# A change to a kernel

A Trainium2 kernel in raw Bass. Each change is traced through the code before it is run; then its result is given, and at the end why.

## The inputs

From the reference program:

~~~python
kernel_name = 'mk_prb_d4_jaxref_r8_e63c30'
~~~

The reference program's inputs, by name, type and shape:

~~~text
L0_attn_x: float32 [4, 1024, 128]
L0_attn_W: float32 [128, 128]
L0_attn_bias: float32 [128]
L0_ffn_W_r: float32 [128, 128]
L0_ffn_W_k: float32 [128, 128]
L0_ffn_W_v: float32 [128, 128]
L0_ffn_mu_r: float32 [128]
L0_ffn_mu_k: float32 [128]
L1_attn_qkv: float32 [128, 3, 16, 64]
L1_attn_out_w: float32 [16, 64, 128]
L1_attn_rpe_bias: float32 [16, 256]
L1_ffn_gate_w: float32 [128, 8]
L1_ffn_gate_b: float32 [8]
L1_ffn_w1: float32 [8, 128, 512]
L1_ffn_b1: float32 [8, 512]
L1_ffn_w2: float32 [8, 512, 128]
L1_ffn_b2: float32 [8, 128]
L1_ffn_ln_g: float32 [128]
L1_ffn_ln_b: float32 [128]
L2_attn_Wq: float32 [128, 128]
L2_attn_Wk: float32 [128, 128]
L2_attn_Wv: float32 [128, 128]
L2_attn_Wo: float32 [128, 128]
L2_ffn_router_w: float32 [128, 8]
L2_ffn_router_b: float32 [8]
L2_ffn_w1: float32 [8, 128, 512]
L2_ffn_b1: float32 [8, 512]
L2_ffn_w2: float32 [8, 512, 128]
L2_ffn_b2: float32 [8, 128]
L2_ffn_ow1: float32 [128, 512]
L2_ffn_ob1: float32 [512]
L2_ffn_ow2: float32 [512, 128]
L2_ffn_ob2: float32 [128]
L3_attn_conv_w: float32 [128, 1, 3]
L3_attn_maa_x: float32 [128]
L3_attn_maa_w: float32 [128]
L3_attn_maa_k: float32 [128]
L3_attn_maa_v: float32 [128]
L3_attn_maa_r: float32 [128]
L3_attn_maa_g: float32 [128]
L3_attn_maa_w1: float32 [128, 160]
L3_attn_maa_w2: float32 [5, 32, 128]
L3_attn_time_decay: float32 [128]
L3_attn_decay_w1: float32 [128, 64]
L3_attn_decay_w2: float32 [64, 128]
L3_attn_Wr: float32 [128, 128]
L3_attn_Wk: float32 [128, 128]
L3_attn_Wv: float32 [128, 128]
L3_attn_Wg: float32 [128, 128]
L3_attn_Wo: float32 [128, 128]
L3_attn_ln_w: float32 [128]
L3_attn_ln_b: float32 [128]
L3_attn_gate_w: float32 [128, 128]
L3_attn_gate_b: float32 [128]
L3_ffn_W_r: float32 [128, 128]
L3_ffn_W_k: float32 [128, 128]
L3_ffn_W_v: float32 [128, 128]
L3_ffn_mu_r: float32 [128]
L3_ffn_mu_k: float32 [128]
~~~

## The kernel

This version passes the check below. Parts that the changes do not touch are left out, as marked.

~~~python
import concourse.bass as bass
from concourse import mybir
from contextlib import ExitStack
import numpy as np
F32 = mybir.dt.float32
BF16 = mybir.dt.bfloat16
U32 = mybir.dt.uint32
I32 = mybir.dt.int32
ALU = mybir.AluOpType
ACT = mybir.ActivationFunctionType
AX = mybir.AxisListType
P = 128
B, T = 4, 1024
N = B * T
NT = N // P
TT = T // P
CH = 512
CT = CH // P
# ... lines 19 to 23 left out
    def sb(self, name, shape, dt=F32):
        return self.ctx.enter_context(self.nc.sbuf_tensor(f"{self.tag}_{name}", shape, dt))
    def ps(self, name, shape=(P, CH), dt=F32):
        return self.ctx.enter_context(self.nc.psum_tensor(f"{self.tag}_{name}", list(shape), dt))
    def sem(self, name):
        s = self.nc.alloc_semaphore(f"{self.tag}_{name}")
        self.sems.append(s)
        return s
# ... lines 32 to 35 left out
def load_columns(sp, sem, dst, src, lo=0, hi=None):
    hi = hi or src.shape[1]
# ... lines 38 to 42 left out
    ph = Phase(nc, "init")
# ... lines 44 to 66 left out
def layernorm(nc, G, tag, loads=None):
    ph = Phase(nc, tag)
    X, XNT = G["X"], G["XNT"]
    stats = ph.sb("stats", [P, NT, 6])
    mean = ph.sb("mean", [P, NT])
    half = ph.sb("half", [P, NT])
# ... lines 73 to 77 left out
    XR = G["XR"]
# ... lines 79 to 130 left out
def channel_mix(nc, G, tag, wr, wk, wv, mu_r, mu_k, attn=None):
    ph = Phase(nc, tag)
    X, XNT = G["X"], G["XNT"]
# ... lines 134 to 148 left out
        ph.sem(n) for n in names)
    with nc.Block() as block:
        @block.vector
        def _(dve):
# ... lines 153 to 157 left out
            with dve.Fori(0, B) as b:
# ... lines 159 to 177 left out
                for h in range(2):
                    c = b * 2 + h
                    dve.wait_ge(tr_done, c + 1)
                    xv = X[:, bass.ds(b * TT + h * CT, CT), :]
# ... lines 182 to 194 left out
        def _(pe):
# ... lines 196 to 199 left out
            pe.sem_inc(x_done, 2)
            with pe.Fori(0, B) as b:
# ... lines 202 to 210 left out
                for h in range(2):
                    c = b * 2 + h
                    pe.wait_ge(k2_done, c + 1)
                    pe.matmul(psr[h][:, :], wv, k2[:, h, :], start=True, stop=True).then_inc(v_done, 1)
# ... lines 215 to 221 left out
def tables(nc, G, rpe, slopes, tab1, qstack, ktail):
    ph = Phase(nc, "tab")
    K = P - 1
# ... lines 225 to 232 left out
    made, scanned, filled, cut, stored = (ph.sem(n) for n in ("made", "scanned", "filled", "cut", "stored"))
    with nc.Block() as block:
        @block.gpsimd
        def _(pool):
# ... lines 237 to 241 left out
            pool.memset(t1[:, 0:K], -30000.0).then_inc(made, 1)
        @block.vector
        def _(dve):
            dve.wait_ge(made, 1)
            dve.tensor_tensor_scan(t1[:, K:K + S], rpe, zero[:, 0:S], 0.0, ALU.add, ALU.add).then_inc(scanned, 1)
            dve.tensor_scalar(t2[:, :], dist[:, :], slopes, None, ALU.mult).then_inc(cut, 1)
            dve.wait_ge(scanned, 1)
            dve.tensor_scalar(t1[:, K + S:K + T], zero[:, S:T], t1[:, K + S - 1:K + S], None,
                              ALU.add).then_inc(filled, 1)
            dve.wait_ge(cut, 1)
            dve.tensor_copy(tail[:, 3, :], t2[:, :]).then_inc(cut, 1)
            dve.wait_ge(cut, 2)
            dve.tensor_tensor(rest[:, :], t2[:, :], tail[:, 3, :], ALU.subtract).then_inc(cut, 1)
            dve.wait_ge(cut, 3)
            dve.tensor_copy(tail[:, 4, :], rest[:, :]).then_inc(cut, 1)
            dve.wait_ge(cut, 4)
            dve.tensor_tensor(tail[:, 5, :], rest[:, :], tail[:, 4, :], ALU.subtract).then_inc(filled, 1)
        @block.sync
        def _(sp):
            sp.wait_ge(filled, 2)
            sp.dma_start(tab1, t1[:, :]).then_inc(stored, 16)
            for b in range(B):
                sp.dma_start(qstack[b * H:(b + 1) * H, 72:78, :], qtail[:, :, :]).then_inc(stored, 16)
                sp.dma_start(ktail[b * H:(b + 1) * H, :, :], tail[:, :, :]).then_inc(stored, 16)
            sp.wait_ge(stored, 16 * (1 + 2 * B))
# ... lines 267 to 295 stand in the diff
    rsum, rinv = ph.sb("rsum", [P, U]), ph.sb("rinv", [P, U])
    pS = [ph.ps(f"S{i}") for i in range(NB)]
# ... lines 298 to 458 stand in the diff
                for t in range(CT):
# ... lines 460 to 526 stand in the diff
        def _(act):
            def project_v(p, s, half):
# ... lines 529 to 656 stand in the diff
    ph.end()
def alibi_split(nc, G, wq, wk, wv, V9, qstack, kparts, scale):
    ph = Phase(nc, "a2s")
    XNT = G["XNT"]
    QF, KF, RQ, RK, vT = (ph.sb(n, [P, T]) for n in ("QF", "KF", "RQ", "RK", "vT"))
    parts = ph.sb("parts", [P, 2, 3, T], BF16)
    pQ, pK, pV, pW = (ph.ps(n, (P, T)) for n in ("Q", "K", "V", "W"))
    q_ps, k_ps, v_ps, f_sb, k_sb, v_sb, w_ps, w_sb = (
        ph.sem(n) for n in ("qps", "kps", "vps", "fsb", "ksb", "vsb", "wps", "wsb"))
    high, rest, stored, ones_set, passed = (ph.sem(n) for n in ("high", "rest", "stored", "onesset", "passed"))
    HU = V9.shape[2]
    STORES = 16 * 12
    QR, KR = qstack.shape[1], kparts.shape[1]
    with nc.Block() as block:
        @block.tensor
        def _(pe):
            with pe.Fori(0, B) as b:
                for ps, w, done in ((pQ, wq, q_ps), (pK, wk, k_ps), (pV, wv, v_ps)):
                    if ps is pQ:
                        pe.wait_ge(rest, b * 6 + 6)
                    for half in range(2):
                        ins = pe.matmul(ps[:, half * CH:(half + 1) * CH], w,
                                        XNT[:, b, 1 + half * CH:1 + (half + 1) * CH], start=True, stop=True)
                    ins.then_inc(done, 1)
                pe.wait_ge(v_sb, b + 1)
                pe.wait_ge(w_sb, b + 1)
                for j in range(TT):
# ... lines 684 to 686 left out
        def _(act):
            with act.Fori(0, B) as b:
                act.wait_ge(q_ps, b + 1)
                act.activation(QF[:, :], pQ[:, :], ACT.Copy, scale=scale).then_inc(f_sb, 1)
                act.wait_ge(k_ps, b + 1)
                act.copy(KF[:, :], pK[:, :]).then_inc(f_sb, 1)
                act.wait_ge(stored, (b + 1) * STORES)
                act.wait_ge(f_sb, b * 2 + 1)
                act.copy(parts[:, 0, 0, :], QF[:, :]).then_inc(high, 1)
                act.wait_ge(f_sb, b * 2 + 2)
                act.copy(parts[:, 1, 0, :], KF[:, :]).then_inc(high, 1)
                act.wait_ge(v_ps, b + 1)
                act.copy(vT[:, :], pV[:, :]).then_inc(v_sb, 1)
        @block.vector
        def _(dve):
            dve.sem_inc(rest, 6)
            dve.sem_inc(w_sb, 1)
            with dve.Fori(0, B) as b:
                for s, F, R in ((0, QF, RQ), (1, KF, RK)):
                    dve.wait_ge(high, b * 2 + s + 1)
                    dve.tensor_tensor(R[:, :], F[:, :], parts[:, s, 0, :], ALU.subtract).then_inc(rest, 1)
                    dve.wait_ge(rest, b * 6 + s * 3 + 7)
                    dve.tensor_copy(parts[:, s, 1, :], R[:, :]).then_inc(rest, 1)
                    dve.wait_ge(rest, b * 6 + s * 3 + 8)
                    dve.tensor_tensor(parts[:, s, 2, :], R[:, :], parts[:, s, 1, :], ALU.subtract).then_inc(rest, 1)
                dve.wait_ge(w_ps, b + 1)
                for h in range(2):
                    for g in range(4):
                        src = pW[:, h * CH:(h + 1) * CH].rearrange("p (t g u d) -> p g u t d", t=CT, g=4, u=HU)
# ... lines 716 to 723 left out
        def _(sp):
            sp.sem_inc(stored, STORES)
            with sp.Fori(0, B) as b:
                for a in range(3):
                    if a == 0:
                        sp.wait_ge(high, b * 2 + 1)
                    else:
                        sp.wait_ge(rest, b * 6 + 7 + a)
                    for c in range(3):
                        dst = bass.AP(qstack.tensor, (b * 16 * QR + a * 24 + c * 8) * T, [[QR * T, 16], [T, 8], [1, T]])
                        sp.dma_start(dst, parts[:, 0, a, :]).then_inc(stored, 16)
# ... lines 735 to 743 left out
def alibi_attention(nc, G, V9, qstack, kparts, ktail):
    ph = Phase(nc, "a2")
    HU = V9.shape[2]
    IT = V9.shape[1]
    MR = 72
    mix = G["XR"][:, :, :].rearrange("p a b -> p (a b)").rearrange("p (i t c) -> p i t c", i=IT, t=TT)
    QS = [ph.sb(f"QS{u}", [P, T], BF16) for u in range(HU)]
    KS = [ph.sb(f"KS{u}", [P, T], BF16) for u in range(HU)]
    identb, maskq, maskk = (ph.sb(n, [P, P], BF16) for n in ("identb", "maskq", "maskk"))
    Vg = ph.sb("Vg", [P, HU, TT, 32])
    NP = 4
    PT = ph.sb("PT", [P, NP, CH])
# ... lines 756 to 759 left out
    rinv = ph.sb("rinv", [P, 2, CT, HU])
    pS = [ph.ps(f"S{i}") for i in range(2)]
    pE = [ph.ps(f"E{i}") for i in range(2)]
    pO = [ph.ps(f"O{i}") for i in range(2)]
# ... lines 764 to 766 left out
    U = len(sunits)
    HELD = 3
    zeroed, consts = ph.sem("zeroed"), ph.sem("consts")
# ... lines 770 to 772 left out
    s_ps, s_max, m_all, m_ps, m_sb, m_part, m_row = (
        ph.sem(n) for n in ("sps", "smax", "mall", "mps", "msb", "mpart", "mrow"))
    e_ps, e_sb, weighed, v_sb = (ph.sem(n) for n in ("eps", "esb", "weighed", "vsb"))
    passed, passed_pe = ph.sem("passed"), ph.sem("passedpe")
    o_sb, t_ps, r_inv, t_used = (ph.sem(n) for n in ("osb", "tps", "rinvs", "tused"))
    def loops(eng, body):
        with eng.Fori(0, IT - 1) as it:
            body(it, False)
        body(IT - 1, True)
    with nc.Block() as block:
        @block.gpsimd
        def _(pool):
# ... lines 785 to 788 left out
            pool.tensor_copy(identb[:, :], G["ident"][:, :]).then_inc(consts, 1)
# ... lines 790 to 796 left out
            def values(it, u):
                pool.tensor_copy(Vg[:, u, :, 0:9], V9[:, bass.ds(it, 1), u, :, :]
                                 .rearrange("p o t d -> p (o t) d")).then_inc(v_sb, 1)
            def split(h, s):
                pool.wait_ge(m_sb, h + 1)
                pool.sem_inc(passed, 1)
                pool.tensor_copy(mrow[:, s, 0, :], minus[:, :]).then_inc(m_part, 1)
                pool.wait_ge(m_part, h * 3 + 1)
                pool.tensor_tensor(res[:, :], minus[:, :], mrow[:, s, 0, :], ALU.subtract).then_inc(m_part, 1)
                pool.wait_ge(m_part, h * 3 + 2)
                pool.sem_inc(passed, 1)
                pool.tensor_copy(mrow[:, s, 1, :], res[:, :]).then_inc(m_part, 1)
                pool.wait_ge(m_part, h * 3 + 3)
                pool.tensor_tensor(mrow[:, s, 2, :], res[:, :], mrow[:, s, 1, :], ALU.subtract).then_inc(m_row, 1)
# ... lines 811 to 823 left out
        def _(sp):
            def load(it, u):
                h = it * HU + u
                sp.dma_start(QS[u][0:MR + 6, :], bass.AP(qstack.tensor, h * (MR + 6) * T, [[T, MR + 6], [1, T]]))\
                  .then_inc(stack_in[u], 16)
                sp.dma_start(KS[u][0:MR, :], bass.AP(kparts.tensor, h * 24 * T, [[0, 3], [T, 24], [1, T]]))\
                  .then_inc(stack_in[u], 16)
                sp.dma_start(KS[u][MR:MR + 6, :], bass.AP(ktail.tensor, h * 6 * T, [[T, 6], [1, T]]))\
                  .then_inc(stack_in[u], 16)
# ... lines 833 to 937 left out
            def body(it, last):
                for u in range(HU):
                    for n, (c, j) in enumerate(eunits):
                        at = (it * HU + u) * U + n
                        off = max(0, j * P - c * CH)
                        act.wait_ge(e_ps, at + 1)
                        act.wait_ge(weighed, at + 1)
                        act.activation(PT[:, n % NP, off:CH], pE[n % 2][:, off:CH], ACT.Exp).then_inc(e_sb, 1)
                        if n == (1 if u == 0 else 0) and not (last and u == HU - 1):
                            rows(it * HU + u + 1)
# ... lines 948 to 965 left out
            def normalise(it, c):
                v = pX[1 - c][:, :].rearrange("p (t u d) -> p t u d", t=CT, u=HU)
                dve.wait_ge(t_ps, 2 * it + c + 1)
                dve.reciprocal(rinv[:, c, :, :], v[:, :, :, 8]).then_inc(r_inv, 1)
                dve.wait_ge(r_inv, 2 * it + c + 1)
                out = (mix[:, it, c * CT:(c + 1) * CT, :] if isinstance(it, int) else
                       mix[:, bass.ds(it, 1), c * CT:(c + 1) * CT, :].rearrange("p o t c -> p (o t) c"))
                dve.tensor_tensor(out.rearrange("p t (u d) -> p t u d", u=HU), v[:, :, :, 0:8],
                                  rinv[:, c, :, :].unsqueeze(3).to_broadcast([P, CT, HU, 8]), ALU.mult).then_inc(t_used, 1)
            def body(it, last):
                for u in range(HU):
                    h = it * HU + u
                    ahead = not (last and u + 2 >= HU)
                    for k in range(U):
                        if ahead:
                            maximum(h + 2, u % 2, k)
                        if u == HU - 1 and k == 6:
                            empty(it, 0, CT)
                        if u == HU - 1 and k == U - HELD:
                            empty(it, 1, U)
                    if ahead:
                        join(h + 2, u % 2)
                for c in range(2):
                    normalise(it, c)
# ... lines 990 to 996 left out
    ph = Phase(nc, "a2o")
    X = G["X"]
    mix = G["XR"][:, :, :].rearrange("p a b -> p (a b)").rearrange("p (i t c) -> p i t c", i=4 * B, t=TT)
    rows = ph.sb("rows", [P, 2, CT, 4, 32])
    mT = ph.sb("mT", [P, 2, CH])
    pT = [ph.ps(f"T{i}") for i in range(2)]
    pY = [ph.ps(f"Y{i}") for i in range(2)]
    r_sb, t_ps, t_sb, y_ps, y_sb = (ph.sem(n) for n in ("rsb", "tps", "tsb", "yps", "ysb"))
    chunks = NT // CT
# ... lines 1006 to 1008 left out
            def turn(c):
                if c >= 2:
                    pe.wait_ge(t_sb, c - 1)
                pe.wait_ge(r_sb, c + 1)
                for j in range(CT):
                    ins = pe.transpose(pT[c % 2][:, j * P:(j + 1) * P],
                                       rows[:, c % 2, j, :, :].rearrange("p g d -> p (g d)"), G["ident"][:, :])
                ins.then_inc(t_ps, 1)
# ... lines 1017 to 1051 left out
    ph = Phase(nc, tag)
    X, XNT = G["X"], G["XNT"]
# ... lines 1054 to 1067 left out
    on = ph.sb("on", [P, CT, P])
    pU = [ph.ps(f"U{i}") for i in range(3)]
    pY = [ph.ps(f"Y{i}") for i in range(2)]
    pR = ph.ps("R")
# ... lines 1072 to 1218 left out
    ph = Phase(nc, tag)
    X, XNT, XR = G["X"], G["XNT"], G["XR"]
# ... lines 1221 to 1229 left out
        ph.sb(n, [P, NT]) for n in ("eid", "rank", "valid", "inval", "spare", "slot", "scf", "gaf", "tmp"))
# ... lines 1231 to 1243 left out
    const, zeroed, scattered, loaded, stored, ob_in = (
        ph.sem(n) for n in ("const", "zeroed", "scattered", "loaded", "stored", "obin"))
# ... lines 1246 to 1248 left out
        ph.sem(n) for n in ("slots", "btps", "btsb", "up", "actup", "down", "actdown", "ytps", "ytsb", "valid"))
# ... lines 1250 to 1432 left out
def wkv(nc, G, tag, w):
    ph = Phase(nc, tag)
    X, XNT = G["X"], G["XNT"]
    HK = 8
    GN_EPS = 1e-5 * 64
    dx, x5, t5a, xa, xb = (ph.sb(n, [P, T]) for n in ("dx", "x5", "t5a", "xa", "xb"))
# ... lines 1439 to 1442 left out
    Sb = ph.sb("Sb", [P, 2, T + 1])
# ... lines 1444 to 1451 left out
    def loops(eng, body):
        with eng.Fori(0, B - 1) as b:
            body(b, False)
        body(B - 1, True)
# ... lines 1456 to 1459 left out
    with nc.Block() as block:
# ... lines 1461 to 1561 left out
        def _(act):
# ... lines 1563 to 1569 left out
            def body(b, last):
# ... lines 1571 to 1594 left out
        def _(dve):
# ... lines 1596 to 1610 left out
            def body(b, last):
# ... lines 1612 to 1657 left out
                step("g2", dve.tensor_scalar(xb[:, :], xa[:, :], w["ln_w"], w["ln_b"], ALU.mult, ALU.add))
                step("gn", dve.tensor_tensor(xa[:, :], xb[:, :], g[:, :], ALU.mult))
                dve.wait_ge(S("o_ps"), b + 1)
                xv = X[:, bass.ds(b * TT, TT), :]
# ... lines 1662 to 1665 left out
    ph = Phase(nc, "fin")
# ... lines 1667 to 1673 left out
def pack(inputs):
    a = {k: np.asarray(v) for k, v in inputs.items()}
    cols, at = [[], [], []], {}
# ... lines 1677 to 1680 left out
        at[name] = (part, sum(c.shape[1] for c in cols[part]), m.shape[1])
# ... lines 1682 to 1715 left out
    w2 = a["L3_attn_maa_w2"]
# ... lines 1717 to 1725 left out
    rows = np.stack([a["L1_ffn_ln_g"], a["L1_ffn_ln_b"], a["L2_ffn_ob2"]])
    return [np.ascontiguousarray(np.concatenate(c, 1)) for c in cols] + [np.ascontiguousarray(rows)], at
def build(nc, x, wts, rows, out, at, stages="0f1g23h"):
    with ExitStack() as ctx:
        def sb(name, shape, dt=F32):
            return ctx.enter_context(nc.sbuf_tensor(name, shape, dt))
        G = dict(X=sb("X", [P, NT, P]), XNT=sb("XNT", [P, B, TP]), XR=sb("XR", [P, NT, P]),
                 WA=sb("WA", [P, max(wts[0].shape[1], wts[2].shape[1])]), ident=sb("ident", [P, P]),
# ... lines 1734 to 1736 left out
        G["WB"] = inner.enter_context(nc.sbuf_tensor("WB", [P, wts[1].shape[1]], F32))
        def w(name, rows=P):
            part, lo, n = at[name]
            return (G["WA"], G["WB"], G["WA"])[part][0:rows, lo:lo + n]
        constants(nc, G, wts, at["rpe"][1])
        if "0" in stages:
            layernorm(nc, G, "n0")
            channel_mix(nc, G, "l0", w("L0W_r"), w("L0W_k"), w("L0W_v"), w("L0mu_r"), w("L0mu_k"), (w("W0"), w("b0")))
        layernorm(nc, G, "n1", lambda sp: sp.wait_ge(G["in1"], G["in1_n"]))
        tab1 = nc.dram_tensor("tab1", [16, P - 1 + T], F32).ap()
        qstack = nc.dram_tensor("qstack", [B * 16, 78, T], BF16).ap()
        ktail = nc.dram_tensor("ktail", [B * 16, 6, T], BF16).ap()
        tables(nc, G, w("rpe", 16), w("slopes", 16), tab1, qstack, ktail)
# ... lines 1750 to 1756 stand in the diff
            ybuf = nc.dram_tensor("slot_out", [8 * 160 + 1, P], F32).ap()
            moe_capacity(nc, G, "f2", w("rw"), w("rb", 8), w("x1"), w("xb1"), w("x2"), w("xb2"), w("ow1"), w("ob1"),
                         w("ow2"), rows, buf, ybuf)
        if "2" in stages:
            kparts = nc.dram_tensor("kparts", [B * 16, 24, T], BF16).ap()
            with nc.sbuf_tensor("V9", [P, 4 * B, 4, TT, 9], F32) as V9:
                alibi_split(nc, G, w("L2q"), w("L2k"), w("L2v"), V9, qstack, kparts, 8 ** -0.5)
                alibi_attention(nc, G, V9, qstack, kparts, ktail)
                alibi_out(nc, G, w("L2o"))
        inner.close()
        in3 = nc.alloc_semaphore("in3")
        layernorm(nc, G, "n3", lambda sp: sp.wait_ge(in3, load_columns(sp, in3, G["WA"], wts[2])))
        if "3" in stages:
            names = ("conv_w maa_x maa_w maa_k maa_v maa_r maa_g time_decay ln_w ln_b gate_b maa_w1 maa_w2 decay_w1 decay_w2 "
                     "Wr Wk Wg Wo gate_w Wv8 mean8 pick").split()
# ... lines 1772 to 1777 left out
def kernel(**inputs):
# ... lines 1779 to 1781 left out
    packed, at = pack(inputs)
# ... lines 1783 to 1789 left out
~~~

## The check

Each version is built for the chip and then run in the instruction-level simulator with its race detector on. The run must end, and the outputs must be finite and agree with the reference within bounds. A version can fail by a data race, a semaphore race, a deadlock, NaN or inf, wrong values, a read of memory that it has not written, or a refusal by the build. The simulator fills memory that was never written with NaN and refuses most reads of bytes that still belong to an earlier tile.

## Change 1, to the kernel above

~~~diff
--- before.py
+++ after.py
@@ -267,29 +267,27 @@
     ph.end()
 def attention(nc, G, wq_all, wk_all, wv_all, wo_all, tab, scale, w1, w2):
     ph = Phase(nc, "a1")
-    X, XNT = G["X"], G["XNT"]
+    X, XNT, XR = G["X"], G["XNT"], G["XR"]
     HG = 2
     D = P // HG
-    NG = wq_all.shape[1] // P
+    NG = 8
     IT = NG * B
     U = HG * TT
     K = P - 1
-    units = [(u, i) for u in range(HG) for i in range(TT)]
-    chunks = [(n, c) for n, (u, i) in enumerate(units) for c in range(i // CT + 1)]
+    chunks = [(i, c, u) for i in range(TT) for c in range(i // CT + 1) for u in range(HG)]
+    turns = [(i, u, c) for i in range(TT) for u in range(HG) for c in range(i // CT + 1)]
     R = len(chunks)
-    last = {n: k for k, (n, c) in enumerate(chunks)}
-    joined = [n for n, (u, i) in enumerate(units) if i >= CT]
+    chunk_at = {key: k for k, key in enumerate(chunks)}
+    turn_at = {key: k for k, key in enumerate(turns)}
+    JOIN = HG * (TT - CT)
+    HALF = R // 2
     NB = 3
     wq, wk, wv, wo = ph.sb("wq", [P, P]), ph.sb("wk", [P, P]), ph.sb("wv", [P, P]), ph.sb("wo", [P, P])
-    tb = ph.sb("tb", [P, HG, T])
-    xb = ph.sb("xb", [P, T])
-    Qf, Kf = ph.sb("Qf", [P, T]), ph.sb("Kf", [P, T])
-    parts = [ph.sb(f"parts{n}", [P, 3, T], BF16) for n in "qk"]
-    QS = [ph.sb(f"QS{s}", [P, HG, 2, T], BF16) for s in range(2)]
-    KS = ph.sb("KS", [P, HG, 3, T], BF16)
-    NPB = 4
-    Pb = G["XR"][:, :, :].rearrange("p (s k) d -> p s (k d)", s=NPB)
-    Sb, PT = w1.rearrange("p (n s t) -> p n s t", n=2, s=2)[:, 0], w1.rearrange("p (n s t) -> p n s t", n=2, s=2)[:, 1]
+    tb = ph.sb("tb", [P, 2, HG, T])
+    Qf, Kf = ph.sb("Qf", [P, 2, T]), ph.sb("Kf", [P, 2, T])
+    PT = ph.sb("PT", [P, 4, T])
+    S_low = w1.rearrange("p (n t) -> p n t", n=4)
+    S_high = XR[:, :, :].rearrange("p (n k) d -> p n (k d)", n=4)
     V = [w2[:, s * T:(s + 1) * T].rearrange("p (j d) -> p j d", j=TT) for s in range(2)]
     mU = [w2[:, (2 + s) * T:(3 + s) * T] for s in range(2)]
     nmax, half_max = ph.sb("nmax", [P, U]), ph.sb("halfmax", [P, 2, U])
@@ -298,161 +296,104 @@
     pT = [ph.ps(f"T{i}") for i in range(2)]
     pO = [ph.ps(f"O{i}") for i in range(2)]
     pP = ph.ps("P")
-    zeroed, w_ok, x_ok, wo_ok, cut, passed = (ph.sem(n) for n in ("zeroed", "wok", "xok", "wook", "cut", "passed"))
-    stack_a, stack_b = ph.sem("stacka"), ph.sem("stackb")
-    LA, LB, LQ = 16 * 14, 16 * 6, 16 * 8
-    tb_in, tb_ok = [ph.sem(f"tbin{u}") for u in range(HG)], [ph.sem(f"tbok{u}") for u in range(HG)]
+    zeroed, w_ok, wv_ok, wo_ok = (ph.sem(n) for n in ("zeroed", "wok", "wvok", "wook"))
+    tb_in = [ph.sem(f"tbin{s}") for s in range(2)]
     q_ps, k_ps, v_ps, q_sb, k_sb, v_sb = (ph.sem(n) for n in ("qps", "kps", "vps", "qsb", "ksb", "vsb"))
-    s_ps, s_sb, m_ok, p_sb, t_ps, t_sb_a, t_sb_d = (
-        ph.sem(n) for n in ("sps", "ssb", "mok", "psb", "tps", "tsba", "tsbd"))
-    pv_ps, o_sb, y_ps, x_sb, r_inv, n_sb = (ph.sem(n) for n in ("pvps", "osb", "yps", "xsb", "rinvs", "nsb"))
-    passed_dve, passed_pe, high = ph.sem("passeddve"), ph.sem("passedpe"), ph.sem("high")
-    on_act = [n % 3 != 1 for n, c in chunks]
-    acts = [k for k in range(R) if on_act[k]]
-    dves = [k for k in range(R) if not on_act[k]]
-    OUT = {6: 0, 7: 1}
-    EARLY = {14: 4}
-    LATE = {0: 0, 1: 1, 2: 2, 3: 3, 15: 5}
-    HIGHS = {3: 0, 5: 1}
-    TAKE = EARLY | {n + 1: j for n, j in LATE.items()}
-    def copied(k):
-        return (t_sb_a, len(acts), acts.index(k) + 1) if on_act[k] else (t_sb_d, len(dves), dves.index(k) + 1)
+    s_ps, s_sb, m_ok, p_sb, r_inv, n_sb = (ph.sem(n) for n in ("sps", "ssb", "mok", "psb", "rinvs", "nsb"))
+    passed_dve, passed_pool = ph.sem("passeddve"), ph.sem("passedpool")
+    t_ps, t_sb_a, t_sb_d, pv_ps, o_sb, y_ps, x_sb = (
+        ph.sem(n) for n in ("tps", "tsba", "tsbd", "pvps", "osb", "yps", "xsb"))
+    PROJECT = {0: 0, 1: 1, 2: 2, 3: 3, 6: 4}
+    OUT = {4: 0, 5: 1}
     def length(i):
         return (i + 1) * P
-    def span(n, c):
-        return c * CH, min((c + 1) * CH, length(units[n][1]))
-    def place(it, n):
-        return it + n // U, n % U
+    def span(i, c):
+        return c * CH, min((c + 1) * CH, length(i))
+    def soft(i, u):
+        return (S_low, S_high)[i % 4 // 2][:, i % 2 * HG + u, 0:length(i)]
+    def ahead(it, b, i):
+        return it + i // TT, (b + i // TT) % B, i % TT
     def loops(eng, body):
-        with eng.Fori(0, NG) as g:
-            with eng.Fori(0, B // 2) as h:
-                body(g * B + h * 2, 0, 3 - h * 2, h * 2 + 1)
-                body(g * B + h * 2 + 1, 1, h * 2, 2 - h * 2)
+        with eng.Fori(0, NG // 2) as g2:
+            for gp in range(2):
+                for b in range(B):
+                    body(g2, gp, b)
+    def number(g2, gp, b):
+        return g2 * (2 * B) + (gp * B + b)
     with nc.Block() as block:
         @block.sync
         def _(sp):
-            def load(g, u):
-                src = bass.AP(tab.tensor, (g * HG + u) * (K + T), [[1, P], [1, T]])
-                sp.dma_start(tb[:, u, :], src).then_inc(tb_in[u], 16)
-            def stack(p, s, bias):
-                sp.wait_ge(cut, p * 6 + 9)
+            def load(g, s):
                 for u in range(HG):
-                    rows = slice(u * D, (u + 1) * D)
-                    for n, (lo, hi) in enumerate(((0, 1), (0, 2))):
-                        sp.dma_start(QS[s][0:D, u, n, :], parts[0][rows, lo, :]).then_inc(stack_a, 16)
-                        sp.dma_start(QS[s][D:P, u, n, :], parts[0][rows, hi, :]).then_inc(stack_a, 16)
-                sp.wait_ge(cut, p * 6 + 12)
-                for u, done in ((0, stack_a), (1, stack_b)):
-                    sp.wait_ge(s_ps, p * R + R // HG * (u + 1))
-                    rows = slice(u * D, (u + 1) * D)
-                    for n, (lo, hi) in enumerate(((0, 0), (1, 1), (2, 0))):
-                        sp.dma_start(KS[0:D, u, n, :], parts[1][rows, lo, :]).then_inc(done, 16)
-                        sp.dma_start(KS[D:P, u, n, :], parts[1][rows, hi, :]).then_inc(done, 16)
-                    bias(u)
-            def group(g, end):
-                def bias(u):
-                    sp.wait_ge(s_sb, NB + (g * B + B - 1) * R + R // HG * (u + 1))
-                    load(g + 1, u)
-                for b in range(1, B + 1):
-                    stack(g * B + b, b % 2, bias if b == B and not end else lambda u: None)
-                if not end:
-                    for u in range(HG):
-                        sp.wait_ge(tb_in[u], g * 16 + 32)
-                        sp.sem_inc(tb_ok[u], B)
-            for u in range(HG):
-                load(0, u)
-            for u in range(HG):
-                sp.wait_ge(tb_in[u], 16)
-                sp.sem_inc(tb_ok[u], B)
-            stack(0, 0, lambda u: None)
-            with sp.Fori(0, NG - 1) as g:
-                group(g, False)
-            sp.sem_inc(tb_ok[0], B)
-            group(NG - 1, True)
-            sp.wait_ge(stack_a, LA * (IT + 2))
-            sp.wait_ge(stack_b, LB * (IT + 2))
+                    src = bass.AP(tab.tensor, (g * HG + u) * (K + T), [[1, P], [1, T]])
+                    sp.dma_start(tb[:, s, u, :], src).then_inc(tb_in[s], 16)
+            for s in range(2):
+                load(s, s)
+            with sp.Fori(0, NG // 2 - 1) as g2:
+                for gp in range(2):
+                    sp.wait_ge(s_sb, (number(g2, gp, 0) + B) * R + NB)
+                    load(g2 * 2 + (gp + 2), gp)
+            for s in range(2):
+                sp.wait_ge(tb_in[s], 16 * NG)
+            sp.sem_inc(tb_in[0], 32)
         @block.gpsimd
         def _(pool):
-            def weights(g):
-                pool.tensor_copy(wq[:, :], wq_all[:, bass.ds(g * P, P)])
-                pool.tensor_copy(wk[:, :], wk_all[:, bass.ds(g * P, P)]).then_inc(w_ok, B)
-            def sequence(b):
-                pool.tensor_copy(xb[:, :], XNT[:, b, 1:1 + T]).then_inc(x_ok, 1)
-            def split(p, F, n):
-                at = p * 6 + n * 3 + 6
-                pool.wait_ge(high, 2 * p + n + 1)
-                pool.tensor_tensor(F[:, :], F[:, :], parts[n][:, 0, :], ALU.subtract).then_inc(cut, 1)
-                pool.wait_ge(cut, at + 1)
-                pool.sem_inc(passed, 1)
-                pool.tensor_copy(parts[n][:, 1, :], F[:, :]).then_inc(cut, 1)
-                pool.wait_ge(cut, at + 2)
-                pool.tensor_tensor(parts[n][:, 2, :], F[:, :], parts[n][:, 1, :], ALU.subtract).then_inc(cut, 1)
-            def splits(p):
-                split(p, Qf, 0)
-                split(p, Kf, 1)
-            def group(g, end):
-                for b in range(1, B + 1):
-                    p = g * B + b
-                    pool.wait_ge(v_ps, p * 2)
-                    pool.sem_inc(passed, 1)
-                    if b == B and not end:
-                        pool.tensor_copy(wv[:, :], wv_all[:, bass.ds((g + 1) * P, P)])
-                    sequence(b % B)
-                    splits(p)
-                    if b == 1:
-                        pool.wait_ge(y_ps, (g * B + 1) * 2)
-                        pool.sem_inc(passed, 1)
-                        pool.tensor_copy(wo[:, :], wo_all[:, bass.ds(g * P, P)]).then_inc(wo_ok, B)
-                    if b == B - 1 and not end:
-                        weights(g + 1)
+            def normalise(it, i):
+                at, _, i0 = ahead(it, 0, i)
+                pool.wait_ge(r_inv, at * TT + i0 + 1)
+                pool.sem_inc(passed_pool, 1)
+                for u in range(HG):
+                    n = i0 * HG + u
+                    pool.tensor_scalar(soft(i0, u), soft(i0, u), rinv[:, n:n + 1], 1.0, ALU.mult,
+                                       ALU.mult).then_inc(n_sb, 1)
             pool.memset(wo[:, :], 0.0)
             pool.memset(mU[1], 0.0).then_inc(zeroed, 1)
-            pool.wait_ge(zeroed, 1)
-            pool.sem_inc(wo_ok, 1)
-            pool.sem_inc(stack_a, LA)
-            pool.sem_inc(stack_b, LB)
-            pool.sem_inc(cut, 6)
-            weights(0)
-            pool.tensor_copy(wv[:, :], wv_all[:, 0:P])
-            sequence(0)
-            splits(0)
-            with pool.Fori(0, NG - 1) as g:
-                group(g, False)
-            pool.sem_inc(w_ok, B)
-            group(NG - 1, True)
+            pool.tensor_copy(wq[:, :], wq_all[:, 0:P])
+            pool.tensor_copy(wk[:, :], wk_all[:, 0:P]).then_inc(w_ok, 1)
+            pool.tensor_copy(wv[:, :], wv_all[:, 0:P]).then_inc(wv_ok, 1)
+            normalise(0, 0)
+            def body(g2, gp, b):
+                it = number(g2, gp, b)
+                g = g2 * 2 + gp
+                for i in range(TT):
+                    normalise(it, i + 1)
+                    if b == 2 and i == 5:
+                        pool.wait_ge(k_ps, it * 2 + 4)
+                        pool.tensor_copy(wq[:, :], wq_all[:, bass.ds((g + 1) * P, P)])
+                        pool.tensor_copy(wk[:, :], wk_all[:, bass.ds((g + 1) * P, P)]).then_inc(w_ok, 1)
+                    if b == 3 and i == 1:
+                        pool.wait_ge(v_ps, it * 2 + 2)
+                        pool.tensor_copy(wv[:, :], wv_all[:, bass.ds((g + 1) * P, P)]).then_inc(wv_ok, 1)
+                    if b == 0 and i == 6:
+                        pool.wait_ge(y_ps, it * 2 + 2)
+                        pool.tensor_copy(wo[:, :], wo_all[:, bass.ds(g * P, P)]).then_inc(wo_ok, 1)
+            loops(pool, body)
         @block.tensor
         def _(pe):
             def project(p, b, job):
                 kind, half = divmod(job, 2)
                 if kind < 2:
-                    if job == 0:
-                        pe.wait_ge(w_ok, p + 1)
-                        pe.wait_ge(v_sb, 2 * p + 2)
-                    else:
-                        pe.wait_ge(k_sb if job == 3 else q_sb, 2 * p + (1 if half else 2))
-                    pe.sem_inc(passed_pe, 1)
                     pe.matmul(pP[:, :], (wq, wk)[kind][:, :], XNT[:, b, 1 + half * CH:1 + (half + 1) * CH],
                               start=True, stop=True).then_inc((q_ps, k_ps)[kind], 1)
                 else:
-                    if half:
-                        pe.wait_ge(v_sb, 2 * p + 3)
-                    else:
-                        pe.wait_ge(x_ok, p + 1)
-                        if isinstance(p, int) and p == 0:
-                            pe.wait_ge(k_sb, 2)
-                        else:
-                            pe.wait_ge(x_sb, 2 * p)
                     for t in range(CT):
                         i = half * CT + t
-                        ins = pe.matmul(pP[:, t * P:(t + 1) * P], xb[:, i * P:(i + 1) * P], wv[:, :], start=True, stop=True)
+                        ins = pe.matmul(pP[:, t * P:(t + 1) * P], XNT[:, b, 1 + i * P:1 + (i + 1) * P], wv[:, :],
+                                        start=True, stop=True)
                     ins.then_inc(v_ps, 1)
+            def evacuated(it, job):
+                if job == 0:
+                    pe.wait_ge(v_sb, it * 2 + 2)
+                elif job in (1, 2):
+                    pe.wait_ge(q_sb, it * 2 + 2 + job)
+                elif job == 3:
+                    pe.wait_ge(k_sb, it * 2 + 3)
+                elif job == 4:
+                    pe.wait_ge(x_sb, it * 2 + 2)
+                else:
+                    pe.wait_ge(v_sb, it * 2 + 3)
             def output(it, s, j):
                 if j == 0:
-                    if isinstance(it, int) and it == IT:
-                        pe.wait_ge(v_sb, it * 2 + 4)
-                    else:
-                        pe.wait_ge(k_sb, it * 2 + 4)
-                    pe.wait_ge(wo_ok, it + 1)
                     pe.wait_ge(o_sb, it * 2 + 2)
                 else:
                     pe.wait_ge(x_sb, it * 2 + 1)
@@ -460,67 +401,87 @@
                     ins = pe.matmul(pP[:, t * P:(t + 1) * P], mU[1 - s][:, (j * CT + t) * P:(j * CT + t + 1) * P], wo[:, :],
                                     start=True, stop=True)
                 ins.then_inc(y_ps, 1)
-            def scores(it, n, s):
-                at, n0 = place(it, n)
-                s = (s + n // U) % 2
-                u, i = units[n0]
-                if n0 == 0:
-                    pe.wait_ge(stack_a, LA * at + 2 * LA)
-                if n0 == TT:
-                    pe.wait_ge(stack_b, LB * at + 2 * LB)
-                for k, (m, c) in enumerate(chunks):
-                    if m == n0:
-                        lo, hi = span(m, c)
-                        pe.wait_ge(s_sb, at * R + k + 1)
-                        for m3, q in enumerate((0, 0, 1)):
-                            ins = pe.matmul(pS[k % NB][:, 0:hi - lo], QS[s][:, u, q, i * P:(i + 1) * P],
-                                            KS[:, u, m3, lo:hi], start=(m3 == 0), stop=(m3 == 2))
-                        ins.then_inc(s_ps, 1)
-            def transposes(it, n):
-                pe.wait_ge(n_sb, it * U + n + 1)
-                for k, (m, c) in enumerate(chunks):
-                    if m == n:
-                        sem, per, nth = copied((k - 2) % R)
-                        pe.wait_ge(sem, it * per + nth + (per if k >= 2 else 0))
-                        lo, hi = span(n, c)
-                        for j in range(lo // P, hi // P):
-                            ins = pe.transpose(pT[k % 2][:, j * P - lo:(j + 1) * P - lo], Pb[:, n % NPB, j * P:(j + 1) * P],
-                                               G["ident"][:, :])
-                        ins.then_inc(t_ps, 1)
-            def values(it, n, s):
-                u, i = units[n]
-                sem, per, nth = copied(last[n])
-                pe.wait_ge(sem, it * per + nth + per)
-                if n == 0:
-                    pe.wait_ge(v_sb, it * 2 + 4)
-                if n in (0, CT):
-                    pe.wait_ge(o_sb, it * 2 + n // CT + 1)
+            def scores(it, b, i, c):
+                at, b0, i0 = ahead(it, b, i)
+                if (i0, c, 0) not in chunk_at:
+                    return
+                if i0 == 0:
+                    pe.wait_ge(q_sb, at * 2 + 2)
+                    pe.wait_ge(k_sb, at * 2 + 2)
+                lo, hi = span(i0, c)
+                for u in range(HG):
+                    k = chunk_at[i0, c, u]
+                    half = slice(u * D, (u + 1) * D)
+                    pe.wait_ge(s_sb, at * R + k + 1)
+                    pe.matmul(pS[k % NB][:, 0:hi - lo], Qf[half, b0 % 2, i0 * P:(i0 + 1) * P], Kf[half, b0 % 2, lo:hi],
+                              start=True, stop=True).then_inc(s_ps, 1)
+            def turn(it, i, u):
+                pe.wait_ge(n_sb, it * U + i * HG + u + 1)
+                for c in range(i // CT + 1):
+                    k = turn_at[i, u, c]
+                    pe.wait_ge((t_sb_a, t_sb_d)[k % 2], it * HALF + k // 2 + 1)
+                    lo, hi = span(i, c)
+                    for j in range(lo // P, hi // P):
+                        ins = pe.transpose(pT[k % 2][:, j * P - lo:(j + 1) * P - lo], soft(i, u)[:, j * P:(j + 1) * P],
+                                           G["ident"][:, :])
+                    ins.then_inc(t_ps, 1)
+            def values(it, s, i):
+                done = turn_at[i, HG - 1, i // CT] + 1
+                pe.wait_ge(t_sb_a, it * HALF + (done + 1) // 2 + 1)
+                pe.wait_ge(t_sb_d, it * HALF + done // 2 + 1)
+                if i == 0:
+                    pe.wait_ge(v_sb, it * 2 + 2)
+                if i in (0, CT):
+                    pe.wait_ge(o_sb, it * 2 + i // CT + 1)
                 for j in range(i + 1):
-                    ins = pe.matmul(pO[i // CT][u * D:(u + 1) * D, i % CT * P:(i % CT + 1) * P],
-                                    V[s][:, j, u * D:(u + 1) * D], PT[:, n % 2, j * P:(j + 1) * P],
-                                    start=(j == 0), stop=(j == i))
+                    for u in range(HG):
+                        half = slice(u * D, (u + 1) * D)
+                        ins = pe.matmul(pO[i // CT][half, i % CT * P:(i % CT + 1) * P], V[s][:, j, half],
+                                        PT[:, i % 2 * HG + u, j * P:(j + 1) * P], start=(j == 0), stop=(j == i))
                 ins.then_inc(pv_ps, 1)
-            def body(it, s, b_before, b_after):
-                for n in range(U):
-                    scores(it, n + 2, s)
-                    if n in OUT:
-                        output(it, s, OUT[n])
-                    if n in EARLY:
-                        project(it + 1, b_after, EARLY[n])
-                    transposes(it, n)
-                    if n >= 1:
-                        values(it, n - 1, s)
-                    if n in LATE:
-                        project(it + 1, b_after, LATE[n])
-                values(it, U - 1, s)
-            pe.sem_inc(s_ps, R)
-            pe.sem_inc(t_ps, R)
+            def body(g2, gp, b):
+                it = number(g2, gp, b)
+                g = g2 * 2 + gp
+                s = b % 2
+                after = (b + 1) % B
+                for i in range(TT):
+                    scores(it, b, i + 2, 0)
+                    if i in PROJECT:
+                        if b == B - 1 and PROJECT[i] == 0:
+                            pe.wait_ge(w_ok, g + 2)
+                        if b == B - 1 and PROJECT[i] == 4:
+                            pe.wait_ge(wv_ok, g + 2)
+                        evacuated(it, PROJECT[i])
+                        project(it + 1, after, PROJECT[i])
+                    if i in OUT:
+                        if OUT[i] == 0:
+                            pe.wait_ge(k_sb, it * 2 + 4)
+                        if b == 1 and OUT[i] == 0:
+                            pe.wait_ge(wo_ok, g + 1)
+                        output(it, s, OUT[i])
+                    turn(it, i, 0)
+                    scores(it, b, i + 2, 1)
+                    turn(it, i, 1)
+                    if i >= 1:
+                        values(it, s, i - 1)
+                evacuated(it, 5)
+                project(it + 1, after, 5)
+                values(it, s, TT - 1)
             pe.wait_ge(zeroed, 1)
+            pe.wait_ge(w_ok, 1)
+            pe.wait_ge(wv_ok, 1)
             for job in range(6):
+                if job in (1, 2):
+                    pe.wait_ge(q_sb, job)
+                elif job in (3, 4):
+                    pe.wait_ge(k_sb, job - 2)
+                elif job == 5:
+                    pe.wait_ge(v_sb, 1)
                 project(0, 0, job)
-            for n in range(2):
-                scores(0, n, 0)
+            for i in range(2):
+                scores(0, 0, i, 0)
             loops(pe, body)
+            pe.wait_ge(v_sb, IT * 2 + 2)
             for j in range(2):
                 output(IT, 0, j)
         @block.scalar
@@ -529,128 +490,119 @@
                 act.wait_ge(v_ps, 2 * p + half + 1)
                 act.copy(V[s][:, half * CT:(half + 1) * CT, :], pP[:, :].rearrange("p (k d) -> p k d", k=CT))\
                    .then_inc(v_sb, 1)
-            def project_k(p, half):
+            def project_k(p, s, half):
                 act.wait_ge(k_ps, 2 * p + half + 1)
-                act.wait_ge(cut, p * 6 + 6)
-                act.copy(Kf[:, half * CH:(half + 1) * CH], pP[:, :]).then_inc(k_sb, 1)
-            def highs(p, n):
-                act.wait_ge((q_sb, k_sb)[n], 2 * p + 2)
-                act.wait_ge(stack_a, LA * p + LA)
-                if n:
-                    act.wait_ge(stack_b, LB * p + LB)
-                act.copy(parts[n][:, 0, :], (Qf, Kf)[n][:, :]).then_inc(high, 1)
-            def exponentials(it, n):
-                at, n0 = place(it, n)
-                u, i = units[n0]
-                if i < CT:
-                    act.wait_ge(s_sb, NB + at * R + last[n0] + 1)
-                else:
-                    act.wait_ge(m_ok, at * len(joined) + joined.index(n0) + 1)
-                act.wait_ge(t_ps, at * R + last[(n0 - NPB) % U] + 1 + (R if n0 >= NPB else 0))
-                act.activation(Pb[:, n0 % NPB, 0:length(i)], Sb[:, n0 % 2, 0:length(i)], ACT.Exp,
-                               bias=nmax[:, n0:n0 + 1], scale=-1.0, accum_out=rsum[:, n0:n0 + 1]).then_inc(p_sb, 1)
-            def copies(it, n):
-                for k, (m, c) in enumerate(chunks):
-                    if m == n and on_act[k]:
-                        lo, hi = span(n, c)
-                        act.wait_ge(t_ps, it * R + R + k + 1)
-                        act.copy(PT[:, n % 2, lo:hi], pT[k % 2][:, 0:hi - lo]).then_inc(t_sb_a, 1)
+                act.copy(Kf[:, s, half * CH:(half + 1) * CH], pP[:, :]).then_inc(k_sb, 1)
+            def exponentials(it, i):
+                at, _, i0 = ahead(it, 0, i)
+                for u in range(HG):
+                    n = i0 * HG + u
+                    if i0 < CT:
+                        act.wait_ge(s_sb, NB + at * R + chunk_at[i0, 0, u] + 1)
+                    else:
+                        act.wait_ge(m_ok, at * JOIN + (i0 - CT) * HG + u + 1)
+                    act.activation(soft(i0, u), soft(i0, u), ACT.Exp, bias=nmax[:, n:n + 1], scale=-1.0,
+                                   accum_out=rsum[:, n:n + 1]).then_inc(p_sb, 1)
+            def copies(it, i):
+                for u in range(HG):
+                    for c in range(i // CT + 1):
+                        k = turn_at[i, u, c]
+                        if k % 2 == 0:
+                            lo, hi = span(i, c)
+                            act.wait_ge(t_ps, it * R + k + 1)
+                            act.copy(PT[:, i % 2 * HG + u, lo:hi], pT[0][:, 0:hi - lo]).then_inc(t_sb_a, 1)
             def empty(it, s, c):
-                act.wait_ge(pv_ps, it * U + U - CT + CT * c)
+                act.wait_ge(pv_ps, it * TT + CT * (c + 1))
                 act.copy(mU[s][:, c * CH:(c + 1) * CH], pO[c][:, :]).then_inc(o_sb, 1)
-            def body(it, s, b_before, b_after):
-                for n in range(U):
-                    if TAKE.get(n) in (2, 3):
-                        project_k(it + 1, TAKE[n] - 2)
-                    if n in HIGHS:
-                        highs(it + 1, HIGHS[n])
-                    if TAKE.get(n) in (4, 5):
-                        project_v(it + 1, 1 - s, TAKE[n] - 4)
-                    copies(it, n)
-                    exponentials(it, n + 2)
-                    if n == U - CT + 1:
+            def body(g2, gp, b):
+                it = number(g2, gp, b)
+                s = b % 2
+                for i in range(TT):
+                    if PROJECT.get(i) in (2, 3):
+                        project_k(it + 1, 1 - s, PROJECT[i] - 2)
+                    if PROJECT.get(i) == 4:
+                        project_v(it + 1, 1 - s, 0)
+                    copies(it, i)
+                    if i == CT + 1:
                         empty(it, s, 0)
+                    exponentials(it, i + 2)
                 project_v(it + 1, 1 - s, 1)
                 empty(it, s, 1)
-            act.sem_inc(p_sb, 2)
-            act.sem_inc(t_sb_a, len(acts))
+            act.sem_inc(t_sb_a, 1)
             act.sem_inc(o_sb, 2)
-            act.sem_inc(v_sb, 2)
-            act.wait_ge(zeroed, 1)
-            highs(0, 0)
             for half in range(2):
-                project_k(0, half)
-            highs(0, 1)
+                project_k(0, 0, half)
             for half in range(2):
                 project_v(0, 0, half)
-            for n in range(2):
-                exponentials(0, n)
+            for i in range(2):
+                exponentials(0, i)
             loops(act, body)
         @block.vector
         def _(dve):
             def project_q(p, s, half):
                 dve.wait_ge(q_ps, 2 * p + half + 1)
-                dve.wait_ge(cut, p * 6 + 3)
-                dve.tensor_scalar(Qf[:, half * CH:(half + 1) * CH], pP[:, :], scale, None, ALU.mult).then_inc(q_sb, 1)
-            def bias(it, n):
-                at, n0 = place(it, n)
-                u, i = units[n0]
-                L = length(i)
-                for k, (m, c) in enumerate(chunks):
-                    if m != n0:
-                        continue
-                    if i == 0:
-                        dve.wait_ge(tb_ok[u], at + 1)
-                    if c == 0:
-                        dve.wait_ge(p_sb, at * U + n0 + 1)
-                    dve.wait_ge(s_ps, at * R + R + k + 1)
+                dve.tensor_scalar(Qf[:, s, half * CH:(half + 1) * CH], pP[:, :], scale, None, ALU.mult).then_inc(q_sb, 1)
+            def bias(g2, gp, b, i, c):
+                it = number(g2, gp, b)
+                at, b0, i0 = ahead(it, b, i)
+                if (i0, c, 0) not in chunk_at:
+                    return
+                table = (gp + (i >= TT and b == B - 1)) % 2
+                if i0 == 0 and b0 == 0:
+                    dve.wait_ge(tb_in[table], g2 * 32 + (64 if gp == 1 and i >= TT else 32))
+                L = length(i0)
+                lo, hi = span(i0, c)
+                first, end = L - 1 - lo, L - hi - 1
+                for u in range(HG):
+                    n, k = i0 * HG + u, chunk_at[i0, c, u]
+                    dve.wait_ge(s_ps, at * R + k + 1)
                     dve.sem_inc(passed_dve, 1)
-                    lo, hi = span(n0, c)
-                    peak = nmax[:, n0:n0 + 1] if i < CT else half_max[:, c, n0:n0 + 1]
-                    first, end = L - 1 - lo, L - hi - 1
-                    dve.tensor_tensor_reduce(out=Sb[:, n0 % 2, lo:hi], in0=pS[k % NB][:, 0:hi - lo],
-                                             in1=tb[:, u, first:(end if end >= 0 else None):-1], scale=-1.0,
+                    peak = nmax[:, n:n + 1] if i0 < CT else half_max[:, c, n:n + 1]
+                    dve.tensor_tensor_reduce(out=soft(i0, u)[:, lo:hi], in0=pS[k % NB][:, 0:hi - lo],
+                                             in1=tb[:, table, u, first:(end if end >= 0 else None):-1], scale=-1.0,
                                              scalar=3.0e38, op0=ALU.add, op1=ALU.min, accum_out=peak).then_inc(s_sb, 1)
-                if i >= CT:
-                    dve.wait_ge(s_sb, NB + at * R + last[n0] + 1)
-                    dve.tensor_tensor(nmax[:, n0:n0 + 1], half_max[:, 0, n0:n0 + 1], half_max[:, 1, n0:n0 + 1],
-                                      ALU.min).then_inc(m_ok, 1)
-            def copies(it, n):
-                for k, (m, c) in enumerate(chunks):
-                    if m == n and not on_act[k]:
-                        lo, hi = span(n, c)
-                        dve.wait_ge(t_ps, it * R + R + k + 1)
-                        dve.tensor_copy(PT[:, n % 2, lo:hi], pT[k % 2][:, 0:hi - lo]).then_inc(t_sb_d, 1)
-            def normalise(it, n):
-                at, n0 = place(it, n)
-                x = Pb[:, n0 % NPB, 0:length(units[n0][1])]
-                dve.wait_ge(p_sb, at * U + n0 + 3)
-                dve.reciprocal(rinv[:, n0:n0 + 1], rsum[:, n0:n0 + 1]).then_inc(r_inv, 1)
-                dve.wait_ge(r_inv, at * U + n0 + 1)
-                dve.tensor_scalar(x, x, rinv[:, n0:n0 + 1], None, ALU.mult).then_inc(n_sb, 1)
+                if c == 1:
+                    dve.wait_ge(s_sb, NB + at * R + chunk_at[i0, 1, HG - 1] + 1)
+                    for u in range(HG):
+                        n = i0 * HG + u
+                        dve.tensor_tensor(nmax[:, n:n + 1], half_max[:, 0, n:n + 1], half_max[:, 1, n:n + 1],
+                                          ALU.min).then_inc(m_ok, 1)
+            def copies(it, i):
+                for u in range(HG):
+                    for c in range(i // CT + 1):
+                        k = turn_at[i, u, c]
+                        if k % 2:
+                            lo, hi = span(i, c)
+                            dve.wait_ge(t_ps, it * R + k + 1)
+                            dve.tensor_copy(PT[:, i % 2 * HG + u, lo:hi], pT[1][:, 0:hi - lo]).then_inc(t_sb_d, 1)
+            def inverse(it, i):
+                at, _, i0 = ahead(it, 0, i)
+                dve.wait_ge(p_sb, at * U + i0 * HG + HG)
+                dve.reciprocal(rinv[:, i0 * HG:i0 * HG + HG], rsum[:, i0 * HG:i0 * HG + HG]).then_inc(r_inv, 1)
             def add(it, b, j):
                 dve.wait_ge(y_ps, it * 2 + j + 1)
-                dve.sem_inc(passed_dve, 1)
                 i = b * TT + j * CT
-                xv = X[:, i:i + CT, :] if isinstance(b, int) else X[:, bass.ds(i, CT), :]
+                xv = X[:, i:i + CT, :]
                 dve.tensor_tensor(xv, xv, pP[:, :].rearrange("p (k d) -> p k d", k=CT), ALU.add).then_inc(x_sb, 1)
-            def body(it, s, b_before, b_after):
-                for n in range(U):
-                    if n in OUT:
-                        add(it, b_before, OUT[n])
-                    if TAKE.get(n) in (0, 1):
-                        project_q(it + 1, 1 - s, TAKE[n])
-                    bias(it, n + 2)
-                    normalise(it, n + 1)
-                    copies(it, n)
+            def body(g2, gp, b):
+                it = number(g2, gp, b)
+                s = b % 2
+                for i in range(TT):
+                    inverse(it, i + 1)
+                    bias(g2, gp, b, i + 2, 0)
+                    if i in OUT:
+                        add(it, (b - 1) % B, OUT[i])
+                    if PROJECT.get(i) in (0, 1):
+                        project_q(it + 1, 1 - s, PROJECT[i])
+                    copies(it, i)
+                    bias(g2, gp, b, i + 2, 1)
             dve.sem_inc(s_sb, NB)
-            dve.sem_inc(t_sb_d, len(dves))
-            dve.wait_ge(zeroed, 1)
+            dve.sem_inc(t_sb_d, 1)
             for half in range(2):
                 project_q(0, 0, half)
-            for n in range(2):
-                bias(0, n)
-            normalise(0, 0)
+            for i in range(2):
+                bias(0, 0, 0, i, 0)
+            inverse(0, 0)
             loops(dve, body)
             for j in range(2):
                 add(IT, B - 1, j)
@@ -1750,7 +1702,8 @@
         if "f" in stages:
             moe_top2(nc, G, "f1", w("gw1"), w("gb1", 8), w("w1"), w("b1"), w("w2"), w("b2", 8), rows)
         if "1" in stages:
-            attention(nc, G, w("L1q"), w("L1k"), w("L1v"), w("L1o"), tab1, 64 ** -0.5, w("w1"), w("w2"))
+            q, k, v, o = (G["WA"][:, at[n][1]:at[n][1] + 1152] for n in ("L1q", "L1k", "L1v", "L1o"))
+            attention(nc, G, q, k, v, o, tab1, 64 ** -0.5, w("w1"), w("w2"))
         layernorm(nc, G, "n2", lambda sp: sp.wait_ge(G["in2"], G["in2_n"]))
         if "g" in stages:
             buf = nc.dram_tensor("slots", [8 * 160 + N, P], F32).ap()
~~~

### Trace

1. The diff, in order.
   - Setup: `NG = 8`; chunk order becomes (i, c, u) and turn order (i, u, c), both 24 long. `tb`, `Qf` and `Kf` are doubled, `PT` is a new [P,4,T], and `S_low` (w1) and `S_high` (XR) hold scores in place. The bf16 splits, `xb`, `QS` and `KS` go.
   - Semaphores: `tb_in` per slot, `wv_ok`, `passed_pool`; `cut`, `stack_a/b`, `tb_ok`, `x_ok`, `high` go.
   - Sync: loads `tb` only. Pool: normalises, copies weights.
   - PE: fp32 scores, new turns, values, and one bank `pP` for projections.
   - ACT and DVE: reordered to match.
   - Caller: 1152-column slices of `WA`.

2. Space. Removed per partition: tb 8K, xb 4K, Qf/Kf 8K, parts 12K, QS 16K, KS 12K = 60K. Added: tb 16K, Qf/Kf 16K, PT 16K = 48K. PSUM stays at 3+2+2+1 = 8 banks. Space closes.

3. Table slots. Each group adds 2 DMAs, 32, to `tb_in[s]`. Four groups per slot give 128 = `16 * NG`. DVE waits `g2 * 32 + 32`: g2=0 slot 0 at 32; gp=0, b=3, i=8 wants slot 1 at 32; gp=1 wants slot 0 at 64. At g2=3 the last wait is 160, met by `sp.sem_inc(tb_in[0], 32)` after 128. Overwrite: `s_sb >= (number+4)*24+3` means every bias of that group has finished. Each wait up to 128 is for the full count with one load of the slot outstanding, as the Trainium skill's DMA page demands. Closed.

4. Does a `pP` writer overtake its reader? Order in trip it: jobs 0–3 at i=0–3, outputs at 4 and 5, job 4 at 6, job 5 last. Job 0 waits v_sb 2it+2 (job 5 of p=it is the 2(it+1)th). Jobs 1 and 2 wait q_sb 2it+3 and 2it+4. Job 3 waits k_sb 2it+3, output 0 k_sb 2it+4, output 1 x_sb 2it+1, job 4 x_sb 2it+2, job 5 v_sb 2it+3. Each names exactly the preceding evacuation. Prologue: q_sb 1, 2; k_sb 1, 2; v_sb 1. Tail: v_sb 66 = 2·33, o_sb 66 = 2+64, x_sb 65. The bank is never shared.

5. Score banks. k waits `s_sb >= at*24+k+1`; with seed 3 that is chunk k-3 done, and 24 is a multiple of 3. DVE issues bias c=0 then c=1, and chunk_at for i0=4 is 8, 9, 10, 11, the same order as PE. Matched.

6. Transposes. Even turns use pT[0] and ACT, odd ones pT[1] and DVE. Wait `it*12 + k//2 + 1` with seed 1 means turn k-2 copied. At i=4 the turns are 8, 9 (u=0) and 10, 11 (u=1). `values(4)`: done=12, so t_sb_a 7 and t_sb_d 7, each 6 copies plus the seed. Correct.

7. Can in-place `soft` be overwritten early? Row i+2 takes the slot of row i-2. Its bias waits `s_ps` from scores issued after `turn(i-2)`, and the Trainium skill's TensorE page says matmuls start and complete in program order, so the transposes have finished reading. Exp waits s_sb or m_ok; Pool waits r_inv, behind p_sb at*16+2·i0+2; PE waits n_sb. RAW and WAR both close. `nmax`, `rsum` and `rinv` follow the same chain one trip later.

8. `PT` slots: row i overwrites row i-2; `values(i-2)` precedes `turn(i)` on PE, and the copy waits t_ps. Qf/Kf slot 1-s: its last score reads are at step 5 of the previous trip, before the new projection. V[1-s]: `values(it-1, 7)` precedes job 4. Closed.

9. `pO`: u=0 writes partitions 0–63 and u=1 64–127, interleaved with separate starts. By the skill's PSUM page, start clears bits per bank and quadrants, so the two groups are independent. Reuse waits o_sb 2it+1 and 2it+2, the exact empties of the previous trip.

10. Weights. wq/wk at b=2, i=5 wait k_ps 2it+4, the projection of b=3, the group's last; PE waits `w_ok` g+2 at b=3. wv waits v_ps 2it+2 at it=4g+3, again the last use; `wv_ok` g+2. wo at b=0 waits y_ps 2it+2, when the previous group's last output is done; PE at b=1 waits `wo_ok` g+1. At it=0, zero wo and zero mU[1] add zero to X, and PE waits `zeroed`.

11. Deadlock around i=2: PE `scores(4,1)` needs chunk 8, done by DVE's `bias(4,0)` before its `copies(2)`. DVE copies needs `turn(2,1)`, which follows that score. `turn(4,1)` needs ACT and DVE copies of `turn(4,0)`, each first in their `copies`. At i=4 DVE's add waits y_ps, whose output waits k_sb from ACT step 3. At i=5 ACT `empty` waits pv_ps 8it+4, from `values(3)` at PE step 4. Pool's b=2 wait needs PE step 3. No cycle.

12. Last trip, it=31: it projects p=32 using weight columns 1024–1151, inside the 1152 slice. Those bytes are neighbours in `WA`; pack's layout is left out, so which columns they are and whether they are loaded is not printed, nor that these names lie in `WA`. The results feed only discarded rows. Waits: q_sb 66, r_inv 257, p_sb 514 are all produced.

13. Operands: Pool `tensor_scalar` is all SBUF; fp32 XNT slices start 4 bytes in, element-aligned. Pool's weight copies follow a wait without the `passed` increment that the old wv and wo copies had. The wait itself stands on the same queue, so data order holds; no printed line shows the increment doing more.

14. No fault follows from the printed lines. The riskiest new access is in-place `soft`, closed by `pe.wait_ge(n_sb, ...)` and the s_ps order. The residual doubt is the 1152-column overrun. The forecast is a pass.

Verdict before the run: it passes the check (chance of passing: 75 in 100).

### Result

The version passed the check.

## Why change 1 passed

A near version failed with a semaphore race:

~~~text
SemaphoreRace: DVE (I-13770) waits for semaphore $106 a1_tbin0 >= 128, which can be met by SP (I-1788) (incremented it to 112), SP (I-1795) (incremented it to 128) and also by SP (I-1821) (incremented it to 160): on hardware the wait may pass after either.
~~~

From that version to this one:

~~~diff
--- before.py
+++ after.py
@@ -301,4 +301,5 @@
     q_ps, k_ps, v_ps, q_sb, k_sb, v_sb = (ph.sem(n) for n in ("qps", "kps", "vps", "qsb", "ksb", "vsb"))
     s_ps, s_sb, m_ok, p_sb, r_inv, n_sb = (ph.sem(n) for n in ("sps", "ssb", "mok", "psb", "rinvs", "nsb"))
+    passed_dve, passed_pool = ph.sem("passeddve"), ph.sem("passedpool")
     t_ps, t_sb_a, t_sb_d, pv_ps, o_sb, y_ps, x_sb = (
         ph.sem(n) for n in ("tps", "tsba", "tsbd", "pvps", "osb", "yps", "xsb"))
@@ -333,7 +334,7 @@
                     sp.wait_ge(s_sb, (number(g2, gp, 0) + B) * R + NB)
                     load(g2 * 2 + (gp + 2), gp)
-            sp.sem_inc(tb_in[0], 32)
             for s in range(2):
                 sp.wait_ge(tb_in[s], 16 * NG)
+            sp.sem_inc(tb_in[0], 32)
         @block.gpsimd
         def _(pool):
@@ -341,4 +342,5 @@
                 at, _, i0 = ahead(it, 0, i)
                 pool.wait_ge(r_inv, at * TT + i0 + 1)
+                pool.sem_inc(passed_pool, 1)
                 for u in range(HG):
                     n = i0 * HG + u
@@ -393,5 +395,4 @@
             def output(it, s, j):
                 if j == 0:
-                    pe.wait_ge(k_sb, it * 2 + 4)
                     pe.wait_ge(o_sb, it * 2 + 2)
                 else:
@@ -454,4 +455,6 @@
                         project(it + 1, after, PROJECT[i])
                     if i in OUT:
+                        if OUT[i] == 0:
+                            pe.wait_ge(k_sb, it * 2 + 4)
                         if b == 1 and OUT[i] == 0:
                             pe.wait_ge(wo_ok, g + 1)
@@ -554,4 +557,5 @@
                     n, k = i0 * HG + u, chunk_at[i0, c, u]
                     dve.wait_ge(s_ps, at * R + k + 1)
+                    dve.sem_inc(passed_dve, 1)
                     peak = nmax[:, n:n + 1] if i0 < CT else half_max[:, c, n:n + 1]
                     dve.tensor_tensor_reduce(out=soft(i0, u)[:, lo:hi], in0=pS[k % NB][:, 0:hi - lo],
~~~

The place where this could most easily have broken is the table semaphore at the end of the sync queue. Slot 0 gets four loads of two DMAs, 16 each, so `tb_in[0]` ends at 128. `sp.sem_inc(tb_in[0], 32)` then lifts it to 160 for the extra trip's wait, `g2 * 32 + 64` at g2=3.

In this version the loop `sp.wait_ge(tb_in[s], 16 * NG)` stands before that increment, so 160 can only follow a completed 128.

The near version had the increment first. Before the last slot-0 load the count is 96. The message lists DMA increments to 112 (I-1788) and 128 (I-1795), and SP's own to 160 (I-1821), all able to meet DVE's wait for 128 (I-13770). That wait is g2=2, gp=1, b=3, i=8. Since 96 + 32 = 128, the wait could be met while the last load is still in flight, and DVE would then read the old table.

The message supplies the deciding rule: a wait must not be satisfiable by an increment that it does not count and that is ordered neither after the wait nor after the increments that it counts. The Trainium skill's DMA page agrees that only the full DMA count means that the data has landed. The near version's effect on a chip was not run.

The trace in hindsight. Step 3 decided it: it recounts 128 and 160 for slot 0 and notes that the increment comes "after 128", although it does not say that the order is what averts a race. Step 14 names in-place `soft` as the riskiest access; the near run shows that `tb_in[0]` also had a narrow margin. Step 12 rested on left-out lines, the layout made by `pack`. The result settles that doubt for the check: the columns read past the eighth group did no harm there.

To carry over. When a queue raises a DMA's semaphore by hand to release a final wait, check that the same queue first waits for the full count of every DMA on that semaphore, or that the increment is otherwise ordered after those DMAs' increments or after the earlier waits. Otherwise the hand increment can meet an earlier wait in place of a load still in flight.
